# A change to a kernel

A Trainium2 kernel in raw Bass. Each change is traced through the code before it is run; then its result is given, and at the end why.

## The inputs

From the reference program:

~~~python
kernel_name = 'mk_adaln_d2_jaxref_r8_d1f6f8'
~~~

The reference program's inputs, by name, type and shape:

~~~text
L0_attn_x: float32 [16, 512, 128]
L0_attn_in_proj_w: float32 [128, 512]
L0_attn_conv_w: float32 [4, 1, 256]
L0_attn_conv_b: float32 [256]
L0_attn_x_proj_w: float32 [256, 48]
L0_attn_dt_proj_w: float32 [16, 256]
L0_attn_dt_proj_b: float32 [256]
L0_attn_A_log: float32 [256, 16]
L0_attn_D: float32 [256]
L0_attn_out_proj_w: float32 [256, 128]
L0_ffn_gate_w: float32 [8, 128]
L0_ffn_w1: float32 [8, 128, 512]
L0_ffn_b1: float32 [8, 512]
L0_ffn_w2: float32 [8, 512, 128]
L0_ffn_b2: float32 [8, 128]
L0_c: float32 [16, 128]
L0_wmod: float32 [128, 768]
L1_attn_Wq: float32 [128, 16, 64]
L1_attn_Wk: float32 [128, 16, 64]
L1_attn_Wv: float32 [128, 16, 64]
L1_attn_Wo: float32 [16, 64, 128]
L1_attn_proj: float32 [64, 64]
L1_attn_W1: float32 [128, 512]
L1_attn_b1: float32 [512]
L1_attn_W2: float32 [512, 128]
L1_attn_b2: float32 [128]
L1_attn_ln1_g: float32 [128]
L1_attn_ln1_b: float32 [128]
L1_attn_ln2_g: float32 [128]
L1_attn_ln2_b: float32 [128]
L1_ffn_gate_w: float32 [16, 128]
L1_ffn_w1: float32 [16, 64, 128]
L1_ffn_w2: float32 [16, 128, 64]
L1_ffn_sfc1: float32 [256, 128]
L1_ffn_sfc2: float32 [256, 128]
L1_ffn_sfc3: float32 [128, 256]
L1_c: float32 [16, 128]
L1_wmod: float32 [128, 768]
~~~

## The kernel

This version passes the check below. Parts that the changes do not touch are left out, as marked.

~~~python
from contextlib import ExitStack
import concourse.bass as bass
from concourse import mybir
F32 = mybir.dt.float32
F32R = mybir.dt.float32r
BF16 = mybir.dt.bfloat16
U32 = mybir.dt.uint32
ALU = mybir.AluOpType
ACT = mybir.ActivationFunctionType
AX = mybir.AxisListType
RMAX = bass.bass_isa.ReduceOp.max
P = 128
NB, T, D = 16, 512, 128
# ... lines 14 to 29 left out
EPS_MOD = 1e-5
# ... lines 31 to 36 left out
    at, where = 0, {}
# ... lines 38 to 46 left out
                      ("b1", E0 * FC), ("w2", E0 * FF), ("b2", J * D), ("wk", HD)])
TWO, TWO_N = columns([("wq", HD), ("mw1", E1 * HE), ("s1", SC * P), ("s2", SC * P), ("w1", FF),
                      ("wo", HD), ("b1", FC), ("w2", FF), ("b2", T),
                      ("g1", 1), ("be1", 1), ("g2", D), ("be2", D), ("gate", E1),
                      ("mw2", E1 * HE), ("s3", SC * D)])
SPLIT_N = TWO["wo"][0]
class Signal:
    def __init__(self, sem, per):
        self.sem, self.per = sem, per
    def __call__(self, batch, n):
        return self.sem, batch * self.per + n
class Chain:
    def __init__(self, eng, signal):
        self.eng, self.step_of, self.n, self.batch = eng, signal, 0, None
    def begin(self, batch):
        assert self.n in (0, self.step_of.per), (self.n, self.step_of.per)
        self.n, self.batch = 0, batch
    def step(self, ins):
        self.n += 1
        ins.then_inc(self.step_of.sem, 1)
        self.eng.wait_ge(*self.step_of(self.batch, self.n))
class Norm:
    def __init__(self, sb, sig, name, eps, xh=None):
        self.eps = eps
        self.st = sb(name + "_st", [P, J, 6])
        self.mv = sb(name + "_mv", [P, J, 2])
        self.ve = sb(name + "_ve", [P, J])
        self.rs = sb(name + "_rs", [P, J])
        self.xh = sb(name + "_xh", [P, J, D]) if xh is None else xh
        self.sums, self.stats, self.veps, self.rstd, self.xhat, self.turned, self.out = (
            sig(name + "_" + n, 1) for n in ("sums", "stats", "veps", "rstd", "xhat", "turned", "out"))
def hold(eng, passed):
    eng.sem_inc(passed, 1)
def norm_dve(dve, ln, src, it, passed):
    norm_stats(dve, ln, src, it, passed)
    norm_apply(dve, ln, src, it)
def norm_stats(dve, ln, src, it, passed):
    dve.wait_ge(*ln.xhat(it, 0))
    for j in range(J):
        last = dve.bn_stats(ln.st[:, j, :], src[:, j, :])
    last.then_inc(ln.sums.sem, 1)
    dve.wait_ge(*ln.sums(it, 1))
    hold(dve, passed)
    for j in range(J):
        last = dve.bn_aggr(ln.mv[:, j, :], ln.st[:, j, :])
# ... lines 92 to 99 stand in the diff
    pool.wait_ge(*ln.stats(it, 1))
    hold(pool, passed)
    pool.tensor_scalar(ln.ve[:, :], ln.mv[:, :, 1], ln.eps, None, ALU.add).then_inc(ln.veps.sem, 1)
    pool.wait_ge(*ln.veps(it, 1))
    pool.tensor_tensor(ln.rs[:, :], ln.ve[:, :], half[:, 0:J], ALU.pow).then_inc(ln.rstd.sem, 1)
def norm_pe(pe, ln, ps, ident, it):
    pe.wait_ge(*ln.xhat(it, 1))
    for j in range(J):
        last = pe.transpose(ps[:, j * P:(j + 1) * P], ln.xh[:, j, :], ident)
    last.then_inc(ln.turned.sem, 1)
def split_product(pe, dst, lhs, rhs):
    pe.matmul(dst, lhs[1], rhs[0], start=True, stop=False)
    pe.matmul(dst, lhs[0], rhs[1], start=False, stop=False)
    return pe.matmul(dst, lhs[0], rhs[0], start=False, stop=True)
def mid(ap, n):
    return ap.unsqueeze(1).to_broadcast([ap.shape[0], n, ap.shape[1]])
def inner(ap, m):
    return ap.unsqueeze(2).to_broadcast([ap.shape[0], ap.shape[1], m])
def adaln_depth2(nc, x, keep, once, one, up1, two, pick16, pickd, out):
    ctx = ExitStack()
    with ctx:
        held = []
        def sem(name):
            held.append(nc.alloc_semaphore(name=name))
            return held[-1]
        def end_part():
            nc.clear_and_free_semaphores(held)
            held.clear()
            nc.all_engine_barrier()
        def sig(name, per):
            return Signal(sem(name), per)
        def sbuf(stack):
            def sb(name, shape, dt=F32):
                return stack.enter_context(nc.sbuf_tensor(name, shape, dt))
            return sb
        x_v = x.rearrange("b (j p) d -> b p j d", p=P)
        out_v = out.rearrange("b (j p) d -> b p j d", p=P)
        gate_rows = nc.dram_tensor("gate_rows", (4, NB, D), F32, kind="Internal").ap()
        pq_dram = nc.dram_tensor("pq_dram", (P, HD), F32, kind="Internal").ap()
        x2_dram = nc.dram_tensor("x2_dram", (NB, P, J * D), F32, kind="Internal").ap()
        h3_dram = nc.dram_tensor("h3_dram", (NB, P, T), F32, kind="Internal").ap()
        kv_dram = nc.dram_tensor("kv_dram", (NB, P, KVW), F32, kind="Internal").ap()
        kept = sbuf(ctx)
        keep_sb = kept("keep_sb", [P, KEEP_N])
        ident, iota, wv = (keep_sb[:, KEEP[n][0]:KEEP[n][0] + KEEP[n][1]] for n in ("ident", "iota", "wv"))
# ... lines 145 to 155 left out
        with ExitStack() as part:
# ... lines 157 to 169 left out
            with nc.Block() as block:
# ... lines 171 to 194 left out
                def _(pe):
                    pe.wait_ge(w_in, 32)
                    for n, src in enumerate(("wkT", "wkT", "wqT", "wqT")):
                        for k in range(PR // 2):
                            pr = (n % 2) * (PR // 2) + k
                            last = pe.matmul(banks[n][:, k * P:(k + 1) * P], W(src, pr * P, (pr + 1) * P),
# ... lines 201 to 235 left out
        with ExitStack() as part:
# ... lines 237 to 254 left out
            xs = sb("xs", [P, J, D])
# ... lines 256 to 263 left out
            S = sb("S", [P, T], BF16)
            Sn = sb("Sn", [P, T], BF16)
            R = sb("R", [P, T])
            dtr = R
            Rb = sb("Rb", [P, T], BF16)
# ... lines 269 to 273 left out
            xh = sb("xh", [P, J, D])
            ao = xh
# ... lines 276 to 305 left out
            two_in, w_in, a_exp, a_neg, init, passed, w_high, w_low = (
# ... lines 307 to 310 left out
            L1, L2 = (Norm(sb, sig, n, EPS_MOD, xh) for n in ("n1", "n2"))
            L3 = Norm(sb, sig, "n3", EPS_MOD)
            (in_done, xraw, zsilu, conv, xc_ok, xdbl, dtr_ok, s_hi, s_mid, s_rem, s_remb, s_lo, s_ok, dtps, dtabs,
             dtexp, dtln, dt_ok, dtx_ok, acc0, bb, cbc, dec_ok, u_ok, scan, z_ok, accum, yz_ok, oproj, ao_ok,
             x1_ok, chainA) = (sig(n, p) for n, p in (
                 ("in_done", 4), ("xraw", 2), ("zsilu", 2), ("conv", 2), ("xc_ok", 1), ("xdbl", 1), ("dtr_ok", 1),
                 ("s_hi", 1), ("s_mid", 1), ("s_rem", 1), ("s_remb", 1), ("s_lo", 1), ("s_ok", 1), ("dtps", 2),
                 ("dtabs", 2), ("dtexp", 1), ("dtln", 1), ("dt_ok", 1), ("dtx_ok", 1), ("acc0", 1), ("bb", NS),
                 ("cbc", NS), ("dec_ok", 2 * NS), ("u_ok", NS), ("scan", NS), ("z_ok", NS), ("accum", NS),
# ... lines 320 to 348 left out
            freed = {"oproj": (BEF, ao_ok, 1), "turn3": (YES, L3.out, 1), "back3": (YES, h3n_ok, 1),
                     "turn2": (BEF, L2.out, 1), "gates": (BEF, gT_ok, 1), "b2": (BEF, b2_ok, 1)}
# ... lines 351 to 358 left out
            freed.update({"logits": (BEF, lshift, 1), "turn1": (NXT, L1.out, 1), "xdbl": (NXT, s_rem, 1)})
# ... lines 360 to 384 left out
            def sweep(eng, step):
                for s in range(-1, 3):
                    step(s)
                with nc.Fori(3, NB - 1, engines=[eng.engine], hint_back_edge=True) as i:
# ... lines 389 to 391 left out
            with nc.Block() as block:
                @block.sync
                def _(sp):
# ... lines 395 to 397 left out
                    def step(s):
                        y, b, a, n = roles(s)
                        if n is not None:
                            sp.wait_ge(*L1.xhat(n, 0))
                            sp.dma_start(xs[:, :, :], x_v[n]).then_inc(x_in.sem, 16)
# ... lines 403 to 416 left out
                    for done in (accum(NB, 0), scan(NB, 0), u_ok(NB, 0), z_ok(NB, 0), dec_ok(NB, 0), dtx_ok(NB, 0)):
# ... lines 418 to 426 left out
                def _(act):
# ... lines 428 to 434 left out
                    def modulate1(n):
                        act.wait_ge(*L1.turned(n, 1))
                        act.wait_ge(*in_done(n, 0))
                        act.activation(hT[:, :], bank1("turn1"), ACT.Identity, scale=modc[:, 0, n, 1:2],
                                       bias=modc[:, 0, n, 0:1]).then_inc(L1.out.sem, 1)
# ... lines 440 to 453 left out
                    def split_x(n):
                        act.wait_ge(*xdbl(n, 1))
                        act.wait_ge(*dtps(n, 0))
                        act.activation(dtr[96:96 + RK, :], bank1("xdbl")[96:96 + RK, :], ACT.Copy)\
                            .then_inc(dtr_ok.sem, 1)
                        act.wait_ge(*s_ok(n, 0))
                        act.activation(Sn[0:96, :], bank1("xdbl")[0:96, :], ACT.Copy).then_inc(s_hi.sem, 1)
                    def round_rest(n):
                        act.wait_ge(*s_rem(n, 1))
                        act.activation(Rb[64:96, :], R[64:96, :], ACT.Copy).then_inc(s_remb.sem, 1)
                    def keep_split(a, n):
# ... lines 465 to 467 left out
                        act.wait_ge(*s_lo(n, 1))
                        act.activation(S[0:96, :], Sn[0:96, :], ACT.Copy).then_inc(s_ok.sem, 1)
# ... lines 470 to 495 left out
                    def modulate2(b):
                        act.wait_ge(*L2.turned(b, 1))
                        act.wait_ge(*up(b, 0))
                        act.activation(hT2[:, :], bank1("turn2"), ACT.Identity, scale=modc[:, 0, b, 3:4],
                                       bias=modc[:, 0, b, 2:3]).then_inc(L2.out.sem, 1)
                        act.wait_ge(*L2.out(b, 1))
# ... lines 502 to 521 left out
                    def modulate3(y):
                        act.wait_ge(*L3.turned(y, 1))
# ... lines 524 to 528 left out
                    def keep_rows(y):
                        act.wait_ge(*hback(y, 1))
                        act.wait_ge(*gps(y, 0))
                        act.activation(h3n[:, :, :].rearrange("p j d -> p (j d)"), bank1("back3"), ACT.Copy)\
                            .then_inc(h3n_ok.sem, 1)
                    def key_square(m, y):
                        act.wait_ge(*kps(y, m + 1))
                        act.wait_ge(*ush(y, 0))
                        act.wait_ge(*ssum(y, m - 1 if m >= 2 else 0))
                        if m < 2:
                            act.wait_ge(*kv_out(y, 0))
                        for head in range(8):
                            last = act.activation(sq[:, m % 2, head * DH:(head + 1) * DH], bank1(f"k{m}")[:, head * DH:(head + 1) * DH], ACT.Square,
                                                  accum_out=ssq[:, m, head:head + 1])
                        last.then_inc(ssum.sem, 1)
                    def key_exp(j, y):
                        act.wait_ge(*ncb_ok(y, 1))
                        act.wait_ge(*ush(y, 2 * J))
                        act.activation(Ek[:, j, :], Ek[:, j, :], ACT.Exp, bias=ncb[:, 0:1]).then_inc(kf.sem, 1)
                    def keep_products(s, y):
                        act.wait_ge(*gps(y, s + 1))
                        act.wait_ge(*ssum(y, 2 * J))
                        act.wait_ge(*kv_out(y, 0))
                        act.activation(Gs[:, s * T:(s + 1) * T], bank1(f"g{s}"), ACT.Copy).then_inc(gs_ok.sem, 1)
                    def keep_sums(s, y):
                        act.wait_ge(*ksps(y, s + 1))
                        act.wait_ge(*kst(y, 0))
                        act.activation(kss[:, s, :], bank1(f"ks{s}"), ACT.Copy).then_inc(kss_ok.sem, 1)
                    def store_sums(y):
                        act.wait_ge(*kst(y, 1))
                        act.wait_ge(*kv_out(y, 0))
                        act.activation(Gs[:, HD:HD + PR], bank1("kst")[:, 0:PR * 48:48], ACT.Copy)\
                            .then_inc(kst_ok.sem, 1)
                        act.wait_ge(*kst_ok(y, 1))
                        act.wait_ge(*gs_ok(y, 2))
                        act.wait_ge(*kvc(y, 1))
                        act.dma_start(kv_dram[y], Gs[:, :]).then_inc(kv_out.sem, 16)
                    def step(s):
                        y, b, a, n = roles(s)
                        for slot in range(SLOTS):
                            if y is not None and slot == 2:
                                modulate3(y)
                            if a is not None and slot == 2:
                                skip(a)
                            if a is not None and slot in (6, 7):
# ... lines 574 to 579 stand in the diff
                                if slot == 13:
                                    keep_gates(b)
                                if slot == 14:
                                    keep_biases(b)
                            if b is not None:
                                for q in UPS_PRE.get(slot, ()):
                                    relu(q, b)
# ... lines 587 to 594 stand in the diff
                                if slot == 3:
                                    keep_rows(y)
                            if b is not None:
                                if slot == 3:
                                    modulate2(b)
                                for q in UPS_POST.get(slot, ()):
                                    relu(q, b)
                            if y is not None:
                                for m in KEYS_POST.get(slot, ())[1:]:
                                    key_square(m, y)
                            if n is not None and slot == 13:
                                round_rest(n)
                            if a is not None and slot + 1 <= NS - 1:
                                decay(slot + 1, a)
                            if b is not None and slot == 5:
                                gate_exp(b)
                            if y is not None:
                                if slot in EXPS:
                                    key_exp(EXPS[slot], y)
                            if n is not None:
                                if slot == 7:
                                    modulate1(n)
                                if slot == 13:
                                    magnitude(0, n)
                                if slot == 14:
                                    magnitude(1, n)
                        if n is not None:
                            keep_split(a, n)
                            decay(0, n, a)
                        if y is not None:
                            keep_sums(0, y)
                            keep_sums(1, y)
                            keep_products(0, y)
                            keep_products(1, y)
                            store_sums(y)
                    sweep(act, step)
                @block.gpsimd
                def _(pool):
                    pool.memset(xpad[:, :, 0:PAD], 0.0).then_inc(init, 1)
                    pool.memset(thirty[:, :], 1.0 / 32).then_inc(init, 1)
                    pool.memset(gp[:, :, :], 0.0).then_inc(init, 1)
                    pool.memset(dec[:, :, 1, 0:1], 0.0).then_inc(init, 1)
                    def add_state(k, a):
                        if k == 0:
                            pool.wait_ge(*acc0(a, 1))
                        pool.wait_ge(*z_ok(a, k + 1))
                        if k < NS - 1:
                            pool.wait_ge(*scan(a, k + 2))
# ... lines 643 to 648 stand in the diff
                        hold(pool, passed)
                        pool.tensor_scalar(mxrun[:, :], mxrun[:, :], cb[:, 0:1], None, ALU.max).then_inc(mxr.sem, 1)
                        pool.wait_ge(*kv_out(y, 0))
                        hold(pool, passed)
                        pool.tensor_copy(Gs[:, HD + PR:], cb[:, :]).then_inc(kvc.sem, 1)
                    def step(s):
                        y, b, a, n = roles(s)
                        for slot in range(SLOTS):
                            if b is not None and slot == 2:
                                if a is not None:
                                    pool.wait_ge(*scan(a, 1))
                                add_state(NS - 1, b)
                            if b is not None and slot == 3:
# ... lines 662 to 669 stand in the diff
                            norm_pool(pool, L3, half, b, passed)
                    sweep(pool, step)
                @block.tensor
                def _(pe):
                    pe.wait_ge(w_in, 48)
                    pe.wait_ge(w_low, E0)
                    def turn1(n, s):
                        free1(pe, "turn1", s)
                        norm_pe(pe, L1, banks[bank_of["turn1"]], ident, n)
                    def in_x(g, n, s):
                        if g == 0:
                            pe.wait_ge(*L1.out(n, 1))
                        free1(pe, f"x{g}", s)
                        pe.matmul(bank1(f"x{g}"), inw[:, g * P:(g + 1) * P], hT[:, :],
                                  start=True, stop=True).then_inc(in_done.sem, 1)
                    def in_z(g, a, s):
                        free1(pe, f"z{g}", s)
                        pe.matmul(bank1(f"z{g}"), inw[:, (G + g) * P:(G + g + 1) * P], hT[:, :],
                                  start=True, stop=True).then_inc(in_done.sem, 1)
                    def x_proj(n, s):
                        pe.wait_ge(*xc_ok(n, 1))
                        free1(pe, "xdbl", s)
                        for g in range(G):
                            last = pe.matmul(bank1("xdbl"), xw[:, g, :], xc[:, g, :],
                                             start=(g == 0), stop=(g == G - 1))
                        last.then_inc(xdbl.sem, 1)
                    def dt_proj(g, n, s):
                        pe.wait_ge(*dtr_ok(n, 1))
                        free1(pe, f"dt{g}", s)
                        pe.matmul(bank1(f"dt{g}"), dtw[96:96 + RK, g * P:(g + 1) * P],
                                  dtr[96:96 + RK, :], start=True, stop=True).then_inc(dtps.sem, 1)
                    def spread(k, which, a, last=None):
                        if k == 0:
                            pe.wait_ge(*s_ok(a, 1))
                            if last is not None:
                                pe.wait_ge(*(z_ok if which else u_ok)(last, NS))
                        else:
                            pe.wait_ge(*(z_ok if which else u_ok)(a, k))
                        at = which * NS + k
                        pe.matmul(banks[which][:, :], pick_sb[:, at:at + 1].to_broadcast([96, P]), S[0:96, :],
                                  start=True, stop=True).then_inc((cbc if which else bb).sem, 1)
                    def out_proj(b, s):
                        free1(pe, "oproj", s)
                        pe.wait_ge(*yz_ok(b, 1))
# ... lines 714 to 718 left out
                    def turn2(b, s):
                        free1(pe, "turn2", s)
                        norm_pe(pe, L2, banks[bank_of["turn2"]], ident, b)
                    def gate_logits(b, s):
                        free1(pe, "logits", s)
                        pe.wait_ge(*L2.out(b, 1))
# ... lines 725 to 772 left out
                    def largest(y, s):
                        pe.wait_ge(*bmx_ok(y, 1))
                        free1(pe, "largest", s)
                        pe.matmul(bank1("largest")[:, 0:P], bmx[:, 0:1].to_broadcast([P, P]), ident,
                                  start=True, stop=True).then_inc(mxb.sem, 1)
                    def products(half_k, y, s):
                        pe.wait_ge(*h3n_ok(y, 1))
                        free1(pe, f"g{half_k}", s)
                        for j in range(J):
                            pe.wait_ge(*kf(y, j + 1))
                            last = pe.matmul(bank1(f"g{half_k}"), h3n[:, j, :], Ek[:, j, half_k * T:(half_k + 1) * T],
                                             start=(j == 0), stop=(j == J - 1))
                        last.then_inc(gps.sem, 1)
                    def sums(half_k, y, s):
                        free1(pe, f"ks{half_k}", s)
                        pe.wait_ge(*kf(y, J))
                        for j in range(J):
                            last = pe.matmul(bank1(f"ks{half_k}")[32 * j:32 * j + 32, :], ones[:, 0:32],
                                             Ek[:, j, half_k * T:(half_k + 1) * T], start=True, stop=True)
                        last.then_inc(ksps.sem, 1)
                    def turn_sums(y, s):
                        free1(pe, "kst", s)
                        pe.wait_ge(*kss_ok(y, 2))
                        for pr in range(PR):
                            half_k, r = divmod(pr, PR // 2)
                            last = pe.matmul(bank1("kst")[:, pr * 48:pr * 48 + P], kss[:, half_k, r * P:(r + 1) * P],
                                             thirty[:, :], start=True, stop=True)
                        last.then_inc(kst.sem, 1)
                    def step(s):
                        y, b, a, n = roles(s)
                        for slot in range(SLOTS):
                            k = slot - 1
                            if a is not None and k > 0:
                                spread(k, 1, a)
                            if y is not None and slot == 8:
                                largest(y, s)
                            if b is not None:
                                if slot == 13:
                                    turn_gates(b, s)
                                if slot == 14:
                                    biases(b, s)
                                for q in UPS_PRE.get(slot, ()):
                                    ups(q, b, s)
                            if a is not None and 0 < k + 1 < NS:
                                spread(k + 1, 0, a)
# ... lines 818 to 825 stand in the diff
                                out_proj(b, s)
                            if b is not None and slot == 4:
                                gate_logits(b, s)
                            if y is not None:
                                for m in KEYS_POST.get(slot, ())[:1]:
                                    key_tile(m, y, s)
                                if slot == 3:
                                    back3(y, s)
                            if b is not None:
                                if slot == 3:
                                    turn2(b, s)
                                for q in UPS_POST.get(slot, ()):
                                    ups(q, b, s)
                            if y is not None:
                                for m in KEYS_POST.get(slot, ())[1:]:
                                    key_tile(m, y, s)
                            if a is not None and slot in (5, 6):
                                in_z(slot - 5, a, s)
                            if b is not None and slot in DOWNS:
                                downs(DOWNS[slot], b, s)
# ... lines 846 to 851 stand in the diff
                            spread(0, 0, n, a)
                        if y is not None:
                            sums(0, y, s)
                            sums(1, y, s)
                        if n is not None:
                            spread(0, 1, n, a)
                        if y is not None:
                            products(0, y, s)
                            turn_sums(y, s)
                            products(1, y, s)
                    sweep(pe, step)
                @block.vector
                def _(dve):
                    dve.wait_ge(a_exp, 1)
                    dve.tensor_scalar(aneg[:, :, :], aneg[:, :, :], -1.0, None, ALU.mult).then_inc(a_neg, 1)
                    dve.wait_ge(init, 4)
                    for n in range(E0):
                        dve.wait_ge(w_high, n + 1)
                        part_n = slice(n * FF, (n + 1) * FF)
                        dve.tensor_tensor(w1_low[:, part_n], staged[:, part_n], w1_high[:, part_n].bitcast(F32),
                                          ALU.subtract).then_inc(w_low, 1)
                    cA, cB, cK = Chain(dve, chainA), Chain(dve, chainB), Chain(dve, chainK)
                    def convolve(g, n):
                        if g == 0:
                            dve.wait_ge(*xc_ok(n, 0))
                            dve.wait_ge(*dt_ok(n, 0))
                        dve.wait_ge(*xraw(n, g + 1))
                        cA.step(dve.tensor_scalar(cv[:, g, :], xpad[:, g, PAD:], convw[:, g, PAD:],
                                                  convb[:, g:g + 1], ALU.mult, ALU.add))
                        for k in range(PAD):
                            ins = dve.scalar_tensor_tensor(cv[:, g, :], xpad[:, g, k:k + T],
                                                           convw[:, g, k:k + 1], cv[:, g, :],
                                                           ALU.mult, ALU.add)
                            if k < PAD - 1:
                                cA.step(ins)
                            else:
                                ins.then_inc(conv.sem, 1)
                    def split_mid(n):
                        dve.wait_ge(*s_hi(n, 1))
                        dve.tensor_tensor(Sn[32:64, :], bank1("xdbl")[32:64, :], Sn[32:64, :], ALU.subtract)\
                           .then_inc(s_mid.sem, 1)
# ... lines 893 to 902 stand in the diff
                        dve.tensor_tensor(dt[:, :, :], pos, ax[:, :, :], ALU.add).then_inc(dt_ok.sem, 1)
                        dve.wait_ge(*dt_ok(n, 1))
                        dve.wait_ge(*u_ok(n, 0))
                        dve.tensor_tensor(dtx[:, :, :], dt[:, :, :], xc[:, :, :], ALU.mult).then_inc(dtx_ok.sem, 1)
                        dve.wait_ge(*dtx_ok(n, 1))
                    def state_input(k, a):
                        dve.wait_ge(*bb(a, k + 1))
                        dve.wait_ge(*scan(a, k))
                        dve.tensor_tensor(u[:, :, :], dtx[:, :, :], mid(banks[0][:, :], G), ALU.mult)\
                           .then_inc(u_ok.sem, 1)
                    def scans(k, a):
                        dve.wait_ge(*u_ok(a, k + 1))
                        dve.wait_ge(*z_ok(a, k))
                        dve.wait_ge(*dec_ok(a, G * (k + 1)))
                        dve.tensor_tensor_scan(h[:, :, :].rearrange("p g t -> p (g t)"),
                                               dec[:, k % 2, :, :].rearrange("p g t -> p (g t)"),
                                               u[:, :, :].rearrange("p g t -> p (g t)"), 0.0,
                                               ALU.mult, ALU.add).then_inc(scan.sem, 1)
                    def weigh(k, a, last):
                        dve.wait_ge(*scan(a, k + 1))
                        dve.wait_ge(*cbc(a, k + 1))
                        if k > 0:
                            dve.wait_ge(*accum(a, k - 1))
                        elif last is not None:
                            dve.wait_ge(*accum(last, NS - 1))
                        dve.tensor_tensor(zz[:, k % 2, :, :], h[:, :, :], mid(banks[1][:, :], G), ALU.mult)\
                           .then_inc(z_ok.sem, 1)
                    def gated(b):
                        dve.wait_ge(*accum(b, NS))
                        dve.wait_ge(*zsilu(b, G))
                        dve.wait_ge(*oproj(b, 0))
                        dve.tensor_tensor(yz[:, :, :], acc[:, :, :], zs[:, :, :], ALU.mult).then_inc(yz_ok.sem, 1)
                    def first_residual(b, a):
                        dve.wait_ge(*oproj(b, 1))
                        dve.wait_ge(*ga_in(b, 16))
                        dve.wait_ge(*x1_ok(b, 0))
                        if a is not None:
                            dve.wait_ge(*L1.turned(a, 1))
                        dve.tensor_tensor(ao[:, :, :], bank1("oproj").rearrange("p (j d) -> p j d", j=J),
                                          mid(ga[:, :], J), ALU.mult).then_inc(ao_ok.sem, 1)
                        dve.wait_ge(*ao_ok(b, 1))
                        dve.wait_ge(*r_in(b, 16))
                        dve.tensor_tensor(x1[:, :, :], x1[:, :, :], ao[:, :, :], ALU.add).then_inc(x1_ok.sem, 1)
                        dve.wait_ge(*x1_ok(b, 1))
                        norm_stats(dve, L2, x1, b, passed)
                    def choose(b):
# ... lines 949 to 951 left out
                        hold(dve, passed)
# ... lines 953 to 955 left out
                        hold(dve, passed)
# ... lines 957 to 963 left out
                        dve.tensor_tensor(lm[:, :, :], lg, m8[:, :, 0:1].to_broadcast([P, J, E0]),
                                          ALU.subtract).then_inc(lshift.sem, 1)
# ... lines 966 to 973 left out
                    def take(e, b):
# ... lines 975 to 977 left out
                        hold(dve, passed)
# ... lines 979 to 981 left out
                    def second_residual(b):
# ... lines 983 to 997 left out
                        norm_stats(dve, L3, x2, b, passed)
# ... lines 999 to 1003 left out
                        dve.wait_ge(*ssum(y, m + 1))
                        dve.wait_ge(*gps(y, 0))
                        dve.wait_ge(*ksps(y, 0))
                        dve.scalar_tensor_tensor(
                            Ek[:, j, s * T:(s + 1) * T].rearrange("p (h k) -> p h k", h=8),
                            inner(ssq[:, m, :], DH), -DIAG, dash, ALU.mult, ALU.add).then_inc(ush.sem, 1)
                    def largest_of_rows(y):
                        dve.wait_ge(*mxb(y, 0))
                        dve.tensor_reduce(bmx[:, :], mxs[:, :], AX.X, ALU.max).then_inc(bmx_ok.sem, 1)
                    def largest(y):
                        dve.wait_ge(*mxb(y, 1))
                        dve.wait_ge(*mxr(y, 0))
                        dve.wait_ge(*kvc(y, 0))
                        dve.tensor_reduce(cb[:, :], bank1("largest")[:, 0:P], AX.X, ALU.max).then_inc(call.sem, 1)
                        dve.wait_ge(*call(y, 1))
                        dve.wait_ge(*kf(y, 0))
                        dve.tensor_scalar(ncb[:, :], cb[:, :], -1.0, None, ALU.mult).then_inc(ncb_ok.sem, 1)
                    def step(s):
                        y, b, a, n = roles(s)
                        cA.begin(n)
                        cB.begin(b)
                        cK.begin(y)
                        for slot in range(SLOTS):
                            k = slot - 1
                            if a is not None and k >= 1:
                                state_input(k, a)
                            if y is not None:
                                if slot == 2:
                                    dve.wait_ge(*L3.turned(y, 0))
                                    norm_apply(dve, L3, x2, y)
                                for m in TILES.get(slot, ()):
                                    key_tile(m, y)
                            if b is not None:
                                if slot == 2:
                                    gated(b)
                                if slot == 3:
                                    norm_apply(dve, L2, x1, b)
                                if slot == 4:
                                    dve.wait_ge(*h2_high(b, 1))
                                    dve.wait_ge(*up(b, 0))
                                    dve.tensor_tensor(hT2l[:, :], hT2[:, :], hT2h[:, :].bitcast(F32), ALU.subtract)\
                                       .then_inc(h2_low.sem, 1)
                            if y is not None and slot == 8:
                                largest(y)
                            if n is not None:
# ... lines 1049 to 1064 stand in the diff
                                scans(k, a)
                                weigh(k, a, b)
                            if b is not None:
                                if slot in TAKES:
                                    take(TAKES[slot], b)
                                if slot == 2:
                                    first_residual(b, a)
                                if slot == 4:
                                    choose(b)
                                if slot == 12:
                                    gates(b)
                            if y is not None and slot == 7:
                                largest_of_rows(y)
                        if b is not None:
                            take(E0 - 1, b)
                        if n is not None:
                            state_input(0, n)
                        if b is not None:
                            second_residual(b)
                    sweep(dve, step)
            end_part()
        sweep_two(nc, ctx, sem, sig, sbuf, banks, pair, ident, iota, wv, shared, modc, ones, half, mxrun, nmx, pickd,
                  gate_rows, x2_dram, h3_dram, kv_dram, out_v)
def sweep_two(nc, ctx, sem, sig, sbuf, banks, pair, ident, iota, wv, shared, modc, ones, half, mxrun, nmx, pickd,
              gate_rows, x2_dram, h3_dram, kv_dram, out_v):
    with ExitStack() as part:
        sb = sbuf(part)
        two_sb, pq = shared[:, 0:TWO_N], shared[:, TWO_N:TWO_N + HD]
        def V2(name):
            at, n = TWO[name]
            return two_sb[:, at:at + n]
        b1c, b2r, g1, be1, g2, be2, gatew = (V2(n) for n in ("b1", "b2", "g1", "be1", "g2", "be2", "gate"))
        wo = V2("wo").rearrange("p (r d) -> p r d", r=PR)
        w2 = V2("w2").rearrange("p (f d) -> p f d", f=FC)
        mw2 = V2("mw2").rearrange("p (r d) -> p r d", r=MC)
        high = sb("high", [P, SPLIT_N], F32R)
        low = sb("low", [P, SPLIT_N], F32R)
        pq_high = sb("pq_high", [P, HD], F32R)
        pq_low = sb("pq_low", [P, HD], F32R)
        def halves(name, first, n):
            a = TWO[name][0] + first
            return high[:, a:a + n], low[:, a:a + n]
        s3w = V2("s3").rearrange("p (r d) -> p r d", r=SC)
        pick = sb("pick", [3 * 32, MC, P], BF16)
        h3 = sb("h3", [P, T])
# ... lines 1110 to 1124 left out
        at = sb("at", [P, 2, T])
# ... lines 1126 to 1163 left out
        w_in, init, nmx_ok, passed, w_high, w_low, b2_col, be12_ok = (
# ... lines 1165 to 1194 left out
        for slot in range(SLOTS):
# ... lines 1196 to 1238 left out
        def sweep(eng, step):
            for s in range(-1, 3):
                step(s)
            with nc.Fori(3, NB - 1, engines=[eng.engine], hint_back_edge=True) as i:
# ... lines 1243 to 1245 left out
        with nc.Block() as block:
# ... lines 1247 to 1285 left out
            def _(act):
# ... lines 1287 to 1338 left out
                def first_norm(d):
                    act.wait_ge(*L5.turned(d, 1))
# ... lines 1341 to 1356 left out
                def modulate(d):
                    act.wait_ge(*L7.turned(d, 1))
# ... lines 1359 to 1420 left out
            def _(pool):
# ... lines 1422 to 1425 left out
                def step(s):
# ... lines 1427 to 1432 left out
                    if e is not None:
                        pool.wait_ge(*x3_ok(e, 1))
                        pool.wait_ge(*ob_ok(e, 0))
                        hold(pool, passed)
                        pool.tensor_copy(x3[:, :, :], x2[:, :, :]).then_inc(x3_kept.sem, 1)
                    if d is not None:
# ... lines 1439 to 1445 left out
                        norm_pool(pool, L6, half, d, passed)
                        pool.wait_ge(*L6.xhat(d, 1))
                        pool.tensor_tensor(t6[:, :, :], L6.xh[:, :, :], mid(gg[:, :], J), ALU.mult).then_inc(t6a.sem, 1)
# ... lines 1449 to 1451 left out
                        norm_pool(pool, L7, half, d, passed)
                    if c is not None:
                        norm_pool(pool, L5, half, c, passed)
# ... lines 1455 to 1626 left out
            def _(dve):
                for n, first in enumerate(range(0, SPLIT_N, T)):
                    dve.wait_ge(w_high, n + 1)
                    dve.tensor_tensor(low[:, first:first + T], two_sb[:, first:first + T], high[:, first:first + T].bitcast(F32), ALU.subtract)\
                       .then_inc(w_low, 1)
                for n, first in enumerate(range(0, HD, T)):
                    dve.wait_ge(w_high, SPLIT_N // T + n + 1)
                    dve.tensor_tensor(pq_low[:, first:first + T], pq[:, first:first + T], pq_high[:, first:first + T].bitcast(F32), ALU.subtract)\
# ... lines 1635 to 1639 left out
                def low_half(low_part, x, high_half, high_ok, low_ok, it):
                    dve.wait_ge(*high_ok(it, 1))
                    dve.tensor_tensor(low_part[:, :], x[:, :], high_half[:, :].bitcast(F32), ALU.subtract)\
# ... lines 1643 to 1648 left out
                def exponent(m, c):
# ... lines 1650 to 1656 left out
                    cC.step(dve.scalar_tensor_tensor(nb[:, :], qs[:, :], -DIAG, qm[:, :], ALU.mult, ALU.subtract))
# ... lines 1658 to 1677 left out
                def choose(d):
                    lg = bankD("lg")[:, 0:J * E1].rearrange("p (j e) -> p j e", j=J)
                    dve.wait_ge(*lg_ok(d, 1))
                    hold(dve, passed)
# ... lines 1682 to 1684 left out
                    hold(dve, passed)
# ... lines 1686 to 1690 left out
                    dve.tensor_tensor(gd[:, :], m8[:, :, 1], m8[:, :, 0], ALU.subtract).then_inc(gd_ok.sem, 1)
# ... lines 1692 to 1705 left out
                def split_dispatch(d):
                    dve.wait_ge(*dT_ok(d, 1))
                    dve.tensor_tensor(dT[32:64, :], dR[32:64, :], dT[32:64, :], ALU.subtract).then_inc(d_mid.sem, 1)
                    dve.tensor_tensor(dR[64:96, :], dR[64:96, :], dT[64:96, :], ALU.subtract).then_inc(d_rem.sem, 1)
                def low_dispatch(d):
                    dve.wait_ge(*d_remb(d, 1))
                    dve.tensor_tensor(dT[64:96, :], dR[64:96, :], dRb[64:96, :], ALU.subtract).then_inc(d_low.sem, 1)
# ... lines 1713 to 1719 left out
                def step(s):
# ... lines 1721 to 1724 left out
                    for slot in range(SLOTS):
# ... lines 1726 to 1731 left out
                        if d is not None and slot == 0:
                            norm_apply(dve, L5, attn, d)
# ... lines 1734 to 1747 left out
                        if d is not None:
                            if slot == 5:
                                dve.wait_ge(*w2ps(d, 1))
                                dve.wait_ge(*t6a(d, 0))
                                norm_stats(dve, L6, ffn, d, passed)
                            if slot == NORM7 - 1:
                                dve.wait_ge(*x3_ok(d, 1))
                                dve.wait_ge(*L7.turned(d, 0))
                                norm_stats(dve, L7, x2, d, passed)
# ... lines 1757 to 1762 left out
                        if d is not None and slot == 5:
                            norm_apply(dve, L6, ffn, d)
                        if d is not None and slot == NORM7 - 1:
                            norm_apply(dve, L7, x2, d)
                    if c is not None:
                        dve.wait_ge(*wo_ok(c, M))
                        dve.wait_ge(*L5.turned(c, 0))
                        norm_stats(dve, L5, attn, c, passed)
# ... lines 1771 to 1811 left out
    one = pack(ONE, ONE_N, {
        "inw": A["L0_attn_in_proj_w"],
        "convw": chunks(A["L0_attn_conv_w"][:, 0, :].T, G), "convb": chunks(A["L0_attn_conv_b"], G),
        "xw": chunks(xw, G), "dtw": (96, A["L0_attn_dt_proj_w"]), "dtb": chunks(A["L0_attn_dt_proj_b"], G),
        "alog": chunks(A["L0_attn_A_log"], G), "dskip": chunks(A["L0_attn_D"], G),
        "outw": chunks(A["L0_attn_out_proj_w"], G), "gate": A["L0_ffn_gate_w"].T,
# ... lines 1818 to 1824 left out
    two = pack(TWO, TWO_N, {
        "wq": A["L1_attn_Wq"], "wo": chunks(A["L1_attn_Wo"].reshape(HD, D), PR), "w1": A["L1_attn_W1"],
        "b1": A["L1_attn_b1"].reshape(FC, P).T, "w2": chunks(A["L1_attn_W2"], FC),
        "b2": np.tile(A["L1_attn_b2"], J)[None], "g1": A["L1_attn_ln1_g"][:, None],
        "be1": A["L1_attn_ln1_b"][:, None], "g2": np.tile(A["L1_attn_ln2_g"], (P, 1)),
        "be2": np.tile(A["L1_attn_ln2_b"], (P, 1)), "gate": A["L1_ffn_gate_w"].T,
# ... lines 1831 to 1845 left out
~~~

## The check

Each version is built for the chip and then run in the instruction-level simulator with its race detector on. The run must end, and the outputs must be finite and agree with the reference within bounds. A version can fail by a data race, a semaphore race, a deadlock, NaN or inf, wrong values, a read of memory that it has not written, or a refusal by the build. The simulator fills memory that was never written with NaN and refuses most reads of bytes that still belong to an earlier tile.

## Change 1, to the kernel above

~~~diff
--- before.py
+++ after.py
@@ -92,8 +92,10 @@
     last.then_inc(ln.stats.sem, 1)
 def norm_apply(dve, ln, src, it):
     dve.wait_ge(*ln.rstd(it, 1))
+    rows(dve, ln, src)
+def rows(eng, ln, src):
     for j in range(J):
-        last = dve.tensor_scalar(ln.xh[:, j, :], src[:, j, :], ln.mv[:, j, 0:1], ln.rs[:, j:j + 1],
+        last = eng.tensor_scalar(ln.xh[:, j, :], src[:, j, :], ln.mv[:, j, 0:1], ln.rs[:, j:j + 1],
                                  ALU.subtract, ALU.mult)
     last.then_inc(ln.xhat.sem, 1)
 def norm_pool(pool, ln, half, it, passed):
@@ -574,6 +576,8 @@
                                 silu_z(slot - 6, a)
                             if n is not None and slot == 11:
                                 silu_x(n)
+                            if n is not None and slot == 12:
+                                split_x(n)
                             if n is not None and slot == 15:
                                 softplus(n)
                             if b is not None:
@@ -587,8 +591,6 @@
                             if n is not None:
                                 if slot in XIN:
                                     keep_x(XIN[slot], n)
-                                if slot == 12:
-                                    split_x(n)
                             if y is not None:
                                 for m in KEYS_POST.get(slot, ())[:1]:
                                     key_square(m, y)
@@ -643,6 +645,13 @@
                         pool.wait_ge(*accum(a, k))
                         pool.tensor_tensor(acc[:, :, :], acc[:, :, :], zz[:, k % 2, :, :], ALU.add)\
                             .then_inc(accum.sem, 1)
+                    def split_low(n, a):
+                        pool.wait_ge(*s_remb(n, 1))
+                        if a is not None:
+                            pool.wait_ge(*accum(a, 12))
+                        pool.tensor_tensor(Sn[64:96, :], R[64:96, :], Rb[64:96, :], ALU.subtract)\
+                            .then_inc(s_lo.sem, 1)
+                        pool.wait_ge(*s_lo(n, 1))
                     def largest_key(y):
                         pool.wait_ge(*call(y, 1))
                         pool.wait_ge(*mxr(y, 0))
@@ -662,8 +671,16 @@
                                 norm_pool(pool, L2, half, b, passed)
                             if n is not None and slot == 6:
                                 norm_pool(pool, L1, half, n, passed)
+                            if n is not None and slot == 7:
+                                if b is not None:
+                                    pool.wait_ge(*L2.turned(b, 1))
+                                pool.wait_ge(*L1.rstd(n, 1))
+                                hold(pool, passed)
+                                rows(pool, L1, xs)
                             if y is not None and slot == 9:
                                 largest_key(y)
+                            if n is not None and slot == 14:
+                                split_low(n, a)
                             if a is not None and slot > 1:
                                 add_state(slot - 2, a)
                         if b is not None:
@@ -818,8 +835,6 @@
                             if n is not None:
                                 if slot in XIN:
                                     in_x(XIN[slot], n, s)
-                                if slot == 12:
-                                    x_proj(n, s)
                             if y is not None and slot == 2:
                                 turn3(y, s)
                             if b is not None and slot == 2:
@@ -846,6 +861,8 @@
                             if n is not None:
                                 if slot == 7:
                                     turn1(n, s)
+                                if slot == 11:
+                                    x_proj(n, s)
                                 if slot in (13, 14):
                                     dt_proj(slot - 13, n, s)
                         if n is not None:
@@ -893,10 +910,6 @@
                         dve.wait_ge(*s_lo(n, 0))
                         dve.tensor_tensor(R[64:96, :], bank1("xdbl")[64:96, :], Sn[64:96, :], ALU.subtract)\
                            .then_inc(s_rem.sem, 1)
-                    def split_low(n):
-                        dve.wait_ge(*s_remb(n, 1))
-                        dve.tensor_tensor(Sn[64:96, :], R[64:96, :], Rb[64:96, :], ALU.subtract)\
-                           .then_inc(s_lo.sem, 1)
                     def softplus(n):
                         dve.wait_ge(*dec_ok(n, 0))
                         dve.wait_ge(*dtln(n, 1))
@@ -1049,16 +1062,10 @@
                                 if slot == 6:
                                     dve.wait_ge(*x_in(n, 16))
                                     norm_stats(dve, L1, xs, n, passed)
-                                if slot == 7:
-                                    if b is not None:
-                                        dve.wait_ge(*L2.turned(b, 1))
-                                    norm_apply(dve, L1, xs, n)
                                 if slot in CONV:
                                     convolve(CONV[slot], n)
                                 if slot == 13:
                                     split_mid(n)
-                                if slot == 14:
-                                    split_low(n)
                             if n is not None and slot == NS:
                                 softplus(n)
                             if a is not None and k >= 0:
~~~

### Trace

1. The hunks, in order.
 - `norm_apply` is split and `rows(eng, ln, src)` appears: reads `src`, `mv`, `rs`, writes `xh`, increments `xhat`.
 - Activation: `split_x` goes to an earlier place in slot 12 (`xdbl` bank, `dtr`, `Sn`, `dtr_ok`, `s_hi`).
 - Pool gains `split_low(n, a)` at slot 14 (`R`, `Rb`, `Sn`, `s_lo`), and at slot 7 `rows(pool, L1, xs)`.
 - PE: `x_proj` moves from early slot 12 to late slot 11 (`xdbl` bank).
 - DVE loses `split_low` and L1's `norm_apply`, with their waits.

2. Are the operands of `rows` legal and written? Pool gets `tensor_scalar(ln.xh[:, j, :], src[:, j, :], ln.mv[:, j, 0:1], ln.rs[:, j:j + 1], ...)`. All are fp32 SBUF tensors; no PSUM operand reaches Pool. The two pointer scalars share fp32. `rs` is written by Pool's `pow` with `rstd` at slot 6, and slot 7 waits `L1.rstd(n, 1)`, which covers the cross-core case the Trainium skill raises in its GPSIMD reference: consecutive Pool instructions are not a barrier between cores. `mv` and `xs` reach Pool through `L1.stats(n,1)`, waited for in `norm_pool`, and DVE had waited `x_in(n, 16)` first. These reads are ordered.

3. Who may still use `xs`, `mv` or `rs` afterwards? The next load waits `L1.xhat(n, 0)`; `norm_stats` waits `ln.xhat(it, 0)` before `bn_stats`. The next `rs` write follows those stats. The Q7 cores run their instruction shares in order, so completion of the last of the four row instructions on all eight cores includes the earlier ones. The single increment on `last` is sufficient.

4. `xh` is also `ao` and L2's `xh`. Does Pool overwrite something still being read? For b present, Pool waits `L2.turned(b, 1)`; that transpose follows `L2.xhat(b,1)`, which follows the residual reading `ao`. With b absent, take n=1: L1's transpose of n=0 must be over. DVE's convolution for n=0 waited `xraw`, which lies behind `in_x`, `L1.out` and `L1.turned`; DVE then issues the n=1 stats, on which Pool waits. For n=0 there is no earlier user. Closed.

5. In the reverse direction, DVE has lost its own wait on `L2.turned(b, 1)`. Can the next `ao` write race with PE's L2 transpose? `first_residual` waits `L1.turned(a, 1)`, where a is the previous step's n. That transpose waits `L1.xhat`, now raised by Pool after `L2.turned(b, 1)`. The order survives through Pool. At the tail a is absent; DVE's expert selection follows `L2.out`, through the logits, so the former L2 transpose is behind it. The lost `rstd` wait is needed only by `rows`; DVE's later convolution still waits `xraw`.

6. Slot 7 could stall Pool in a cycle. `L2.turned` needs DVE and PE slot 3, and Pool's L2 norm precedes slot 7. L1 stats are issued by DVE in slot 6 before `scans(5)`. To arrive there DVE needs `weigh(4)`, whose wait is `accum(a,3)`, produced by Pool at slot 4. Pool's slot 5 has `add_state(3)`, waiting `scan(a,5)`, issued by DVE slot 5. No cycle.

7. `split_low`: `Sn[64:96]` is bf16, `R[64:96]` fp32, `Rb[64:96]` bf16, all SBUF at partition 64, and the ALU operation is the same subtraction. Activation writes `Sn[0:96]` with `s_hi`; DVE reads the third band and raises `s_rem`; Activation's `round_rest` waits `s_rem(n,1)` and raises `s_remb`; Pool waits `s_remb(n,1)`. So DVE's read of `Sn[64:96]` and both inputs are complete before Pool overwrites. The next `R` write waits `s_lo(n, 0)`, and the next `Rb` write follows the next `s_rem`. `keep_split` waits `s_lo(n, 1)`; the chain still passes through DVE's later `s_rem`, so it also carries the earlier DVE middle subtraction. Part of `keep_split` is left out, but no edge behind `s_lo` has gone.

8. Does Pool slot 14 deadlock? `accum(a, 12)` counts `add_state(0)` to `add_state(11)`; at slot 13 Pool ran `add_state(11)`, so it is attainable. DVE slot 13 runs `split_mid` before `scans(12)`; Activation's `round_rest(13)` is before `decay(14)`. DVE can run `weigh(13)` at slot 14 with `accum(a,12)`. Only `weigh(14)`, at slot 15, needs `add_state(12)`, after Pool is released. For n=0 with a absent the extra wait is skipped; with n absent the function is skipped.

9. Semaphores: L1's `xhat` now has only Pool as producer, four row instructions and one increment per batch; `s_lo` has only Pool, one per batch. The old DVE calls are removed, so no count doubles. `hold` raises `passed`, and no printed wait uses it. Clears stand behind `end_part`, after the block.

10. `x_proj` at slot 11 waits `xc_ok(n,1)`, which `silu_x` produces at Activation slot 11. If a convolution ran in slot 11, DVE would need `bb(a,11)` from PE slot 10 and, for slot 11's weigh, `cbc(a,11)` from PE's start of slot 11; both come before `x_proj`. Activation's `split_x` at slot 12 then finds `xdbl(n,1)` issued at PE slot 11. Both moved ahead of the `UPS_PRE` work of slot 12, in the same relative direction, so this pair has no crossing.

11. Is the bank free at the new place? `free1(pe, "xdbl", s)` waits for the bank's preceding user, from an assignment in left-out lines. If that user were an `ups` tile of slot 12, or were freed by DVE after `weigh(11)` (which needs PE's slot-12 `spread(11,1)`), PE would hang. The printed lines name no such user. The next user waits `s_rem`, the last PSUM reader in the split chain; earlier `dtr` and `s_hi` reads by Activation precede it. The deciding assignment is not visible, so this remains a risk and not a finding.

12. Timing of `split_x`: `s_ok(n, 0)` and `dtps(n, 0)` are previous-batch counts, already reached, so `Sn` and `dtr` are reusable at the earlier slot. Its values do not change.

13. Forecast: the riskiest new access is Pool's write of the shared `xh`, closed by `L2.turned(b, 1)` forward and `L1.turned(a, 1)` backward. The moved split is closed by `s_remb` and `s_lo`. The only remaining doubt is a possible hang on the unseen bank order of `xdbl`; the printed lines support a pass.

Verdict before the run: it passes the check (chance of passing: 73 in 100).

### Result

The version passed the check. It also gave the right result on a Trainium2 chip.

## Why change 1 passed

A near version failed with a data race:

~~~text
RaceCondition: Serialization hazard (Pool instruction with Q7 core 4 reading SBUF partitions 64-79 then Pool instruction with Q7 core 0 reading SBUF partitions 64-79): the earlier instruction is Pool instruction #37 and engine Pool is only synchronized with Pool instructions through #36 when the current instruction issues; two Q7 cores both reading, or both writing, the same 16 SBUF partitions at the same time can corrupt data and hang the Pool engine (seen on trn2 hardware). Make the Pool engine wait for the earlier instruction's completion before it issues the current one.
Earlier instruction:
[cut]
~~~

From that version to this one:

~~~diff
--- before.py
+++ after.py
@@ -646,8 +646,11 @@
                         pool.tensor_tensor(acc[:, :, :], acc[:, :, :], zz[:, k % 2, :, :], ALU.add)\
                             .then_inc(accum.sem, 1)
-                    def split_low(n):
+                    def split_low(n, a):
                         pool.wait_ge(*s_remb(n, 1))
+                        if a is not None:
+                            pool.wait_ge(*accum(a, 12))
                         pool.tensor_tensor(Sn[64:96, :], R[64:96, :], Rb[64:96, :], ALU.subtract)\
                             .then_inc(s_lo.sem, 1)
+                        pool.wait_ge(*s_lo(n, 1))
                     def largest_key(y):
                         pool.wait_ge(*call(y, 1))
@@ -678,5 +681,5 @@
                                 largest_key(y)
                             if n is not None and slot == 14:
-                                split_low(n)
+                                split_low(n, a)
                             if a is not None and slot > 1:
                                 add_state(slot - 2, a)
~~~

The change could most easily have broken at `split_low`, a Pool instruction on `[64:96]`. Its Q7 cores are counted from partition 64, so core 0 takes 64-79. In a Pool instruction on all 128 partitions, core 4 takes them. Issue order on Pool does not keep these two cores apart.

The deciding rule comes from the message: two Q7 cores must not both read, or both write, the same 16 partitions at once. The Trainium skill's GPSIMD reference separately states that consecutive Pool instructions are no barrier between cores.

Before the subtraction, `pool.wait_ge(*accum(a, 12))` waits for `add_state(11)`, issued in slot 13. After it, `pool.wait_ge(*s_lo(n, 1))` holds back `add_state(12)`, which follows in slot 14. With `a` absent, `s_remb(n, 1)` lies behind PE's transpose of Pool's own `L1.xhat(n, 1)`.

The near version has neither added wait. Its message names core 4 reading 64-79, then core 0 reading 64-79: full-width first, offset second. That is the side `accum(a, 12)` closes; the pair is likely `add_state(11)` and `split_low`. The reverse side, closed by `s_lo(n, 1)`, was not reported, and adding either wait alone was not run. In the earlier passing kernel the subtraction ran on DVE.

The trace in hindsight. The forecast was right, but the deciding risk was missed. Step 7 followed the data of `split_low` and step 8 tested `accum(a, 12)` only for deadlock; neither set the offset instruction beside its full-width Pool neighbours.

Step 13 is false: "The moved split is closed by `s_remb` and `s_lo`" and "The only remaining doubt is a possible hang". The near version kept `s_remb` and the `s_lo` increment and raced. The version that passed adds the `accum(a, 12)` wait and Pool's own `s_lo(n, 1)` wait; the message shows the need for the first side, and the second follows from the same rule.

The slot and semaphore counts in steps 6, 8 and 10 recount correctly. Step 11 rested on left-out bank lines, and steps 5, 7 and 10 partly on left-out bodies. The pass settles the `xdbl` hang doubt.

To carry over. When work on a partition slice that does not start at 0 moves to Pool, map its Q7 cores from the slice's start and check that Pool waits for completion between it and the full-width Pool instructions on both sides.
